# A change to a kernel

A Trainium2 kernel in raw Bass. Each change is traced through the code before it is run; then its result is given, and at the end why.

## The inputs

From the reference program:

~~~python
kernel_name = 'mk_sandwich_d1_jaxref_r4_2e9ffb'
_drawn_inputs = setup_inputs
def setup_inputs(seed: int=0):
    np.random.seed(seed)
    _w = jnp.asarray
    def _L0_attn_setup():
        import math
        import jax, jax.numpy as jnp
        import numpy as np
        N_HEADS = 16
        D_EMBED = 256
        key = jax.random.key(seed)
        ks = jax.random.split(key, 5)
        b, l, d = (2, 512, D_EMBED)
        return {'x': jax.random.normal(ks[0], (b, l, d), dtype=jnp.float32), 'w_in': jax.random.normal(ks[1], (3 * d, d), dtype=jnp.float32) * 0.02, 'b_in': jax.random.normal(ks[2], (3 * d,), dtype=jnp.float32) * 0.02, 'w_out': jax.random.normal(ks[3], (d, d), dtype=jnp.float32) * 0.02, 'b_out': jax.random.normal(ks[4], (d,), dtype=jnp.float32) * 0.02}
    _L0_attn_in = _L0_attn_setup()
    def _L0_ffn_setup():
        import jax, jax.numpy as jnp
        import numpy as np
        B, S, D, F, E, R = (4, 512, 256, 1024, 8, 4)
        key = jax.random.key(seed)
        ks = jax.random.split(key, 8)
        s_in = 1.0 / np.sqrt(D)
        s_ff = 1.0 / np.sqrt(F)
        return {'hidden_states': jax.random.normal(ks[0], (B, S, D), jnp.float32), 'gate_W': jax.random.normal(ks[1], (E, D), jnp.float32) * s_in, 'gate_b': jnp.zeros((E,), jnp.float32), 'wi_W': jax.random.normal(ks[2], (F, D), jnp.float32) * s_in, 'wi_b': jnp.zeros((F,), jnp.float32), 'wo_W': jax.random.normal(ks[3], (D, F), jnp.float32) * s_ff, 'wo_b': jnp.zeros((D,), jnp.float32), 'lora_A': jax.random.normal(ks[4], (E, R, D), jnp.float32) * s_in, 'lora_B': jax.random.normal(ks[5], (E, F, R), jnp.float32) * 0.02}
    _L0_ffn_in = _L0_ffn_setup()
    _d = {'L0_attn_x': _L0_attn_in['x'], 'L0_attn_w_in': _L0_attn_in['w_in'], 'L0_attn_b_in': _L0_attn_in['b_in'], 'L0_attn_w_out': _L0_attn_in['w_out'], 'L0_attn_b_out': _L0_attn_in['b_out'], 'L0_ffn_gate_W': _L0_ffn_in['gate_W'], 'L0_ffn_gate_b': _L0_ffn_in['gate_b'], 'L0_ffn_wi_W': _L0_ffn_in['wi_W'], 'L0_ffn_wi_b': _L0_ffn_in['wi_b'], 'L0_ffn_wo_W': _L0_ffn_in['wo_W'], 'L0_ffn_wo_b': _L0_ffn_in['wo_b'], 'L0_ffn_lora_A': _L0_ffn_in['lora_A'], 'L0_ffn_lora_B': _L0_ffn_in['lora_B']}
    _x0 = _d['L0_attn_x']
    _d['L0_attn_x'] = jax.random.normal(jax.random.fold_in(jax.random.key(seed), 1), (8, 512, 256), dtype=_x0.dtype)
    del _x0
    return _d
def setup_inputs(seed=0):
    import zlib
    import numpy as np
    out = dict(_drawn_inputs(seed))
    spreads = {'L0_ffn_gate_b': (0.0, 0.1), 'L0_ffn_wi_b': (0.0, 0.1), 'L0_ffn_wo_b': (0.0, 0.1)}
    factors = {}
    for name, (base, spread) in spreads.items():
        noise = np.random.default_rng([zlib.crc32(name.encode()), seed]).standard_normal(out[name].shape)
        drawn = base * np.exp(spread * noise) if base else spread * noise
        out[name] = jnp.asarray(drawn.astype(out[name].dtype))
    for name, factor in factors.items():
        out[name] = (out[name] * factor).astype(out[name].dtype)
    return out
~~~

## The kernel

This version passes the check below. Parts that the changes do not touch are left out, as marked.

~~~python
from contextlib import ExitStack
import numpy as np
import concourse.bass as bass
from concourse import mybir
F32 = mybir.dt.float32
F32R = mybir.dt.float32r
BF16 = mybir.dt.bfloat16
ALU = mybir.AluOpType
ACT = mybir.ActivationFunctionType
AX_X = mybir.AxisListType.X
B, L, D, H, F, E, R = 8, 512, 256, 16, 1024, 8, 4
NT = L // 128
EPS = 1e-5
PIECES = 5
XB = 4
PAIRS = 32
NS = 6
GATE_STEPS = 16
BV, BO, BW = slice(0, 256), slice(256, 512), slice(512, 768)
ALL, HALVES = (0, 1, 2, 3), ((0, 1), (2, 3))
def flat(ap):
    return ap.rearrange("p a b -> p (a b)")
def sandwich(nc, x, wqk, wv, bqk, wout, wgate, wi, lora, wib, wo, brows, bg, ident, out):
    with ExitStack() as ctx:
        def sb(name, shape, dt=F32):
            return ctx.enter_context(nc.sbuf_tensor(name, shape, dt))
        def sem(name):
            return ctx.enter_context(nc.semaphore(name))
        ps = [ctx.enter_context(nc.psum_tensor(f"ps{i}", [128, 512], F32)) for i in range(NS)]
        pu = [ctx.enter_context(nc.psum_tensor(f"pu{i}", [128, 512], F32)) for i in range(8 - NS)]
        xb = sb("xb", [128, XB, NT, D])
        xn = sb("xn", [128, NT, D])
        xnT = sb("xnT", [128, 2, 2, L], F32R)
        qk = sb("qk", [128, 4, 2, L], F32R)
        stack = sb("stack", [128, PIECES, 2, 2, L], F32R)
        vo = sb("vo", [128, 2, NT, D])
        oT = sb("oT", [128, 2, L])
        y = sb("y", [128, NT, D])
        y2 = sb("y2", [128, NT, D])
# ... lines 40 to 44 left out
        wi_r = sb("wi_r", [128, 2, 2, F], F32R)
        wo_r = sb("wo_r", [128, 2, 8, D], F32R)
        lb_r = sb("lb_r", [98, F], F32R)
        br_r = sb("br_r", [3, 768], BF16)
        wout_s = sb("wout_s", [128, 2, D])
        bqk_s = sb("bqk_s", [128, 4])
        wg_s = sb("wg_s", [128, 2, 40])
        bg_s = sb("bg_s", [40, 1])
        id_s = sb("id_s", [128, 128])
        ones_r = sb("ones_r", [3, 128], BF16)
        halves = sb("halves", [128, NT])
        w8 = sb("w8", [128, NT, E])
        nmax = sb("nmax", [128, 8])
# ... lines 58 to 70 left out
        wqk_st = flat(oT[:]).rearrange("p (c m) -> p c m", c=2)
        wv_st = y[:, 0:2, :]
        rows_st = flat(y2[0:1, 0:3, :])
        rest = y2[0:1, 3, :]
        rows23 = flat(vo[0:1, 0]).bitcast(BF16).rearrange("p (a b) -> p a b", a=2)
        wi_st = flat(vo[:, 1, :, :])
        wo_st = xb[:, 2:4].rearrange("p x t d -> p (x t d)").rearrange("p (f d) -> p f d", f=8)
        lst = flat(y2[0:98])
# ... lines 79 to 83 left out
        bg_loaded, wout_loaded, lora_loaded, rows_moved = sem("bg_l"), sem("wout_l"), sem("lora_l"), sem("rows_m")
        lora_moved = sem("lora_m")
        stacked = [sem(f"stacked{i}") for i in range(PIECES)]
        stored = [sem(f"stored{i}") for i in range(XB + 1)]
        const_set, rows_split = sem("const_set"), sem("rows_split")
        qk_split, v_split = sem("qk_split"), sem("v_split")
        late_high, late_low = sem("late_high"), sem("late_low")
        scored, maxed, exped = sem("scored"), sem("maxed"), sem("exped")
# ... lines 92 to 105 left out
        def tensor(e):
            turn = [0]
            def take(unit, signal, value):
                while turn[0] % len(banks) in filling:
                    turn[0] += 1
# ... lines 111 to 123 left out
            def pair(g):
                if g >= B * PAIRS:
                    return
                piece, t, c = g // 8, g % 8 // 2, g % 2
                if g % 8 == 0:
                    e.wait_ge(stacked[piece % PIECES], 128 * (piece // PIECES + 1))
                for p in range(2):
                    i = 2 * g + p
                    st = stack[64 * p:64 * p + 64, piece % PIECES]
                    if i >= NS:
                        e.wait_ge(exped, i - NS + 1)
                    e.matmul(ps[i % NS][:], st[:, 0, c, t * 128:(t + 1) * 128], st[:, 1, c, :], start=True,
                             stop=True).then_inc(scored, 1)
            def transposes(bank, src, c):
                for t in range(NT):
                    p = e.transpose(bank[:, t * 128:(t + 1) * 128], src[:, t, c * 128:(c + 1) * 128], id_s[:])
                return p
            def x_t(b, c):
                if here(b):
                    bank = banks[take(("xnT", b, c), xnT_low, 2 * b + c + 1)]
                    e.wait_ge(normed[0], 4 * b + 4)
                    transposes(bank, xn, c).then_inc(xnT_ps, 1)
            def q_k(b, m):
                if here(b):
                    bank = banks[take(("qk", b, m), qk_low, 4 * b + m + 1)]
                    if m == 0:
                        e.wait_ge(xnT_low, 2 * b + 2)
                    three(bank[:], lambda a, k: wqk_r[:, a, k, m * 128:(m + 1) * 128], lambda a, k: xnT[:, a, k, :],
                          (0, 1), True, True).then_inc(qk_ps, 1)
            def value(b, u):
                if here(b):
                    bank = banks[take(("v", b, u), v_here, 2 * b + u + 1)]
                    for k in range(2):
                        t = 2 * u + k
                        o = bank[:, k * 256:(k + 1) * 256]
                        three(o, lambda a, c: xnT[:, a, c, t * 128:(t + 1) * 128], lambda a, c: wv_r[:, a, c, :],
                              (0, 1), True, False)
                        p = e.matmul(o, ones_r[:], br_r[:, BV], start=False, stop=True)
                    p.then_inc(v_ps, 1)
            def o_t(b, c):
                if here(b):
                    bank = banks[take(("oT", b, c), oT_here, 2 * b + c + 1)]
                    e.wait_ge(scaled, 4 * b + 4)
                    transposes(bank, vo[:, b % 2], c).then_inc(oT_ps, 1)
            def project(b, u):
                if here(b):
                    bank = banks[take(("y", b, u), y_here, 2 * b + u + 1)]
                    e.wait_ge(oT_here, 2 * b + 2)
                    for k in range(2):
                        t = 2 * u + k
                        o = bank[:, k * 256:(k + 1) * 256]
                        for c in range(2):
                            e.matmul(o, oT[:, c, t * 128:(t + 1) * 128], wout_s[:, c, :], start=c == 0, stop=False)
                        p = e.matmul(o, ones_r[:], br_r[:, BO], start=False, stop=True)
                    p.then_inc(y_ps, 1)
            def y_t(b, c):
                if here(b):
                    bank = banks[take(("yT", b, c), yT_low, 2 * b + c + 1)]
                    e.wait_ge(normed[2], 4 * b + 4)
                    transposes(bank, y, c).then_inc(yT_ps, 1)
            def gate(b):
                if here(b):
                    bank = banks[take(("gate", b), gT_here, b + 1)]
                    e.wait_ge(yT_low, 2 * b + 2)
                    three(bank[0:40, :], lambda a, c: wg_r[:, a, c, :], lambda a, c: yT[:, a, c, :], (0, 1), True,
                          True).then_inc(gate_ps, 1)
            def gate_t(b):
                if here(b):
                    bank = banks[take(("gs", b), gated, GATE_STEPS * b + 1)]
                    e.wait_ge(gT_here, b + 1)
                    for t in range(NT):
                        p = e.transpose(bank[:, t * 40:(t + 1) * 40], gT[:, t * 128:(t + 1) * 128], id_s[0:40, 0:40])
                    p.then_inc(gs_ps, 1)
            def masked_t(b):
                if here(b):
                    bank = banks[take(("lt", b), lt_here, b + 1)]
                    e.wait_ge(gated, GATE_STEPS * b + GATE_STEPS)
                    for t in range(NT):
                        p = e.transpose(bank[0:98, t * 128:(t + 1) * 128], ms[:, t, :], id_s[:])
                    p.then_inc(lt_ps, 1)
            def f1(b, f):
                if here(b):
                    bank = banks[take(("f1", b, f), f1_low, 8 * b + f + 1)]
                    three(bank[:], lambda a, c: wi_r[:, a, c, f * 128:(f + 1) * 128], lambda a, c: yT[:, a, c, :],
                          (0, 1), True, False)
                    if f == 0:
                        e.wait_ge(lt_here, b + 1)
                    e.matmul(bank[:], lb_r[:, f * 128:(f + 1) * 128], lt_r[:], start=False, stop=True).then_inc(f1_ps, 1)
            def f2(b, t, part):
                if here(b):
                    u, k = divmod(t, 2)
# ... lines 215 to 228 left out
            e.wait_ge(qk_split, 5)
            q_k(0, 0), q_k(0, 1), q_k(0, 2), q_k(0, 3)
            e.wait_ge(v_split, 2)
            e.wait_ge(rows_moved, 32)
            e.wait_ge(const_set, 11)
            value(0, 0), value(0, 1)
            pair(0), pair(1)
            for b in range(B):
                def slot(s):
                    pair(PAIRS * b + s + 2)
                if b == 1:
                    e.wait_ge(wout_loaded, 16)
                    e.wait_ge(late_low, 11)
                    e.wait_ge(lora_moved, 16)
                slot(0), f1(b - 2, 5)
                slot(1), f1(b - 2, 6)
                slot(2), f1(b - 2, 7)
                slot(3), o_t(b - 1, 0)
                slot(4), o_t(b - 1, 1)
                slot(5), x_t(b + 1, 0)
                slot(6), project(b - 1, 0)
                slot(7), project(b - 1, 1)
                slot(8), x_t(b + 1, 1)
                slot(9), q_k(b + 1, 0)
                slot(10), q_k(b + 1, 1)
                slot(11), q_k(b + 1, 2)
                slot(12), q_k(b + 1, 3)
                slot(13), f2(b - 2, 0, 0)
                slot(14), f2(b - 2, 0, 1)
                slot(15), f2(b - 2, 1, 0)
                slot(16), f2(b - 2, 1, 1), y_t(b - 1, 0)
                slot(17)
                slot(18), y_t(b - 1, 1)
                slot(19), f2(b - 2, 2, 0)
                slot(20), gate(b - 1)
                slot(21), f2(b - 2, 2, 1)
                slot(22), gate_t(b - 1), f2(b - 2, 3, 0)
                slot(23), f2(b - 2, 3, 1)
                slot(24), value(b + 1, 0)
                slot(25), value(b + 1, 1)
                slot(26), masked_t(b - 1)
                slot(27), f1(b - 1, 0)
                slot(28), f1(b - 1, 1)
                slot(29), f1(b - 1, 2)
                slot(30), f1(b - 1, 3)
                slot(31), f1(b - 1, 4)
            b = B - 1
            f1(b - 1, 5), f1(b - 1, 6), f1(b - 1, 7)
            for bank in ps:
                held[len(banks)] = (exped, 2 * PAIRS * B)
                banks.append(bank)
# ... lines 280 to 289 left out
        def scalar(e):
            def pair(g):
                b, k = divmod(g, PAIRS)
                j, t, c = k // 8, k % 8 // 2, k % 2
                for p in range(2):
                    i = 2 * g + p
                    h = 8 * c + 2 * j + p
                    if b >= 2 and k == 0 and p == 0:
                        e.wait_ge(ratioed, 2 * (b - 2) + 2)
                    e.wait_ge(maxed, i + 1)
                    e.activation(ps[i % NS][:], ps[i % NS][:], ACT.Exp, bias=nmax[:, i % 8:i % 8 + 1],
                                 accum_out=ssum[:, b % 2, t, h:h + 1]).then_inc(exped, 1)
            def x_t(b, c):
                if here(b):
                    e.wait_ge(xnT_ps, 2 * b + c + 1)
                    e.activation(xnT[:, 0, c], bank_of["xnT", b, c][:], ACT.Copy).then_inc(xnT_high, 1)
            def q_k(b, m):
                if here(b):
                    if m == 0 and b:
                        for piece in range(4 * b - 4, 4 * b):
                            e.wait_ge(stacked[piece % PIECES], 128 * (piece // PIECES + 1))
                    e.wait_ge(qk_ps, 4 * b + m + 1)
                    e.activation(qk[:, m // 2 * 2, m % 2], bank_of["qk", b, m][:], ACT.Identity,
                                 bias=bqk_s[:, m:m + 1]).then_inc(qk_high, 1)
            def value(b, u):
                if here(b):
                    e.wait_ge(v_ps, 2 * b + u + 1)
                    e.activation(flat(vo[:, b % 2, 2 * u:2 * u + 2, :]), bank_of["v", b, u][:],
                                 ACT.Copy).then_inc(v_here, 1)
            def o_t(b, c):
                if here(b):
                    e.wait_ge(oT_ps, 2 * b + c + 1)
                    e.activation(oT[:, c, :], bank_of["oT", b, c][:], ACT.Copy).then_inc(oT_here, 1)
            def project(b, u):
                if here(b):
                    e.wait_ge(y_ps, 2 * b + u + 1)
                    e.activation(flat(y[:, 2 * u:2 * u + 2, :]), bank_of["y", b, u][:], ACT.Copy).then_inc(y_here, 1)
            def y_t(b, c):
                if here(b):
                    e.wait_ge(yT_ps, 2 * b + c + 1)
                    e.activation(yT[:, 0, c], bank_of["yT", b, c][:], ACT.Copy).then_inc(yT_high, 1)
            def gate(b):
                if here(b):
                    e.wait_ge(gate_ps, b + 1)
                    e.activation(gT, bank_of["gate", b][0:40, :], ACT.Identity, bias=bg_s[:, 0:1]).then_inc(gT_here, 1)
            def gate_exp(b):
                if here(b):
                    e.wait_ge(gated, GATE_STEPS * b + 3)
                    e.activation(g8[:, 1], g8[:, 0], ACT.Exp).then_inc(gate_exped, 1)
            def masked_t(b):
                if here(b):
                    e.wait_ge(lt_ps, b + 1)
                    e.activation(lt_r[:], bank_of["lt", b][0:98, :], ACT.Copy).then_inc(lt_here, 1)
            def f1(b, f):
                if here(b):
                    e.wait_ge(f1_ps, 8 * b + f + 1)
                    e.activation(inter[:, 0, f, :], bank_of["f1", b, f][:], ACT.Relu).then_inc(f1_high, 1)
            def f2(b, u):
                if here(b):
                    e.wait_ge(f2_ps, 2 * b + u + 1)
                    if b and u == 0:
                        e.wait_ge(added[3], 4 * b)
                    e.activation(flat(y2[:, 2 * u:2 * u + 2, :]), bank_of["f2", b, u][:], ACT.Copy).then_inc(y2_here, 1)
            def high(to, of, loaded, n):
                e.wait_ge(loaded, n)
                e.activation(to, of, ACT.Copy).then_inc(late_high, 1)
            def half(i):
                return slice(512 * i, 512 * i + 512)
# ... lines 358 to 360 left out
            e.wait_ge(bqk_loaded, 16)
            e.wait_ge(qk_split, 5)
            q_k(0, 0), q_k(0, 1), q_k(0, 2), q_k(0, 3)
            e.wait_ge(rows_moved, 32)
            value(0, 0), value(0, 1)
            for b in range(B):
                def slot(s):
                    pair(PAIRS * b + s)
                    if b == 0 and s == 0:
                        high(wg_r[:, 0], wg_s[:], wg_loaded, 16)
                    if b == 0 and 1 <= s < 5:
                        high(wo_r[:, 0, 2 * s - 2:2 * s], wo_st[:, 2 * s - 2:2 * s], wo_loaded, 16)
                    if b == 0 and 7 <= s < 9:
                        high(wi_r[:, 0, 1, half(s - 7)], wi_st[:, half(s - 7)], wi_loaded, 32)
                    if b == 0 and 15 <= s < 17:
                        high(lb_r[:, half(s - 15)], lst[:, half(s - 15)], lora_loaded, 32)
                if b == 1:
                    e.wait_ge(bg_loaded, 16)
                slot(0), f1(b - 2, 4)
                slot(1), f1(b - 2, 5)
                slot(2), f1(b - 2, 6)
                slot(3), f1(b - 2, 7)
                slot(4), o_t(b - 1, 0)
                slot(5), o_t(b - 1, 1)
                slot(6), x_t(b + 1, 0)
                slot(7), project(b - 1, 0)
                slot(8), project(b - 1, 1)
                slot(9), x_t(b + 1, 1)
                slot(10), q_k(b + 1, 0)
                slot(11), q_k(b + 1, 1)
                slot(12), q_k(b + 1, 2)
                slot(13), q_k(b + 1, 3)
                slot(14)
                slot(15)
                slot(16)
                slot(17), f2(b - 2, 0), y_t(b - 1, 0)
                slot(18)
                slot(19), y_t(b - 1, 1)
                slot(20)
                slot(21), gate(b - 1)
                slot(22)
                slot(23)
                slot(24), f2(b - 2, 1), gate_exp(b - 1)
                if b == 0:
                    e.wait_ge(late_low, 9)
                slot(25), value(b + 1, 0)
                slot(26), value(b + 1, 1)
                slot(27), masked_t(b - 1)
                slot(28), f1(b - 1, 0)
                slot(29), f1(b - 1, 1)
                slot(30), f1(b - 1, 2)
                slot(31), f1(b - 1, 3)
            b = B - 1
            for f in range(4, 8):
                f1(b - 1, f)
            o_t(b, 0), o_t(b, 1)
            project(b, 0), project(b, 1)
# ... lines 418 to 423 left out
        def vector(e):
            def pair(g):
                if g < B * PAIRS:
                    for i in (2 * g, 2 * g + 1):
                        e.wait_ge(scored, i + 1)
                        e.tensor_reduce(nmax[:, i % 8:i % 8 + 1], ps[i % NS][:], AX_X, ALU.max,
                                        negate=True).then_inc(maxed, 1)
            def low(to, bank, high, signal):
                e.tensor_tensor(to, bank[:], high.bitcast(F32), ALU.subtract).then_inc(signal, 1)
            def x_t(b, c):
                if here(b):
                    e.wait_ge(xnT_high, 2 * b + c + 1)
                    low(xnT[:, 1, c], bank_of["xnT", b, c], xnT[:, 0, c], xnT_low)
            def q_k(b, m):
                if here(b):
                    e.wait_ge(qk_high, 4 * b + m + 1)
                    e.scalar_tensor_tensor(qk[:, m // 2 * 2 + 1, m % 2], bank_of["qk", b, m][:], bqk_s[:, m:m + 1],
                                           qk[:, m // 2 * 2, m % 2].bitcast(F32), ALU.add,
                                           ALU.subtract).then_inc(qk_low, 1)
            def y_t(b, c):
                if here(b):
                    e.wait_ge(yT_high, 2 * b + c + 1)
                    low(yT[:, 1, c], bank_of["yT", b, c], yT[:, 0, c], yT_low)
            def f1(b, f):
                if here(b):
                    e.wait_ge(f1_high, 8 * b + f + 1)
                    e.scalar_tensor_tensor(inter[:, 1, f, :], bank_of["f1", b, f][:], 0.0,
                                           inter[:, 0, f, :].bitcast(F32), ALU.max, ALU.subtract).then_inc(f1_low, 1)
            def tile_stats(i, n, src, t):
                e.bn_stats(st6[n][:, t, :], src[:, t, :]).then_inc(stats[i], 1)
            def whole_stats(i, n, b, ts):
                e.wait_ge(stats[i], 8 * b + (4 if ts[0] else 0) + len(ts))
                for t in ts:
                    e.bn_aggr(mv[n][:, t, :], st6[n][:, t, :]).then_inc(stats[i], 1)
            def x_stats(b):
                if here(b):
                    e.wait_ge(x_loaded[b % XB], 16 * (b // XB + 1))
                    if b:
                        e.wait_ge(normed[0], 4 * b)
                    for t in ALL:
                        tile_stats(0, 0, xb[:, b % XB], t)
                    whole_stats(0, 0, b, ALL)
            def y_stats(b, ts=ALL):
                if here(b):
                    for t in ts:
                        if t % 2 == 0:
                            e.wait_ge(y_here, 2 * b + t // 2 + 1)
                        tile_stats(1, 1, y, t)
                    whole_stats(1, 1, b, ts)
            def sum_stats(b, ts=ALL):
                if here(b):
                    for t in ts:
                        e.wait_ge(added[1], 4 * b + t + 1)
                        tile_stats(2, 1, xb[:, b % XB], t)
                    whole_stats(2, 1, b, ts)
            def y2_stats(b, ts=ALL):
                if here(b):
                    for t in ts:
                        if t % 2 == 0:
                            e.wait_ge(y2_here, 2 * b + t // 2 + 1)
                        tile_stats(3, 2, y2, t)
                    whole_stats(3, 2, b, ts)
            def ratio(b):
                if here(b):
                    e.wait_ge(exped, 2 * PAIRS * (b + 1))
                    if b:
                        e.wait_ge(scaled, 4 * b)
                    e.reciprocal(srec[:], ssum[:, b % 2]).then_inc(ratioed, 1)
                    e.wait_ge(ratioed, 2 * b + 1)
                    e.tensor_tensor(sone[:], ssum[:, b % 2], srec[:], ALU.mult).then_inc(ratioed, 1)
            def wide(i):
                return g1[:, i, :].unsqueeze(2).to_broadcast([128, NT, E])
            def gate_1(b):
                if here(b):
                    n = GATE_STEPS * b
                    lg = gs[:, :, 0:8]
                    e.wait_ge(gs_ps, b + 1)
                    e.tensor_copy(flat(gs[:]), bank_of["gs", b][:, 0:160]).then_inc(gated, 1)
                    e.wait_ge(gated, n + 1)
                    e.tensor_reduce(g1[:, 0, :], lg, AX_X, ALU.max).then_inc(gated, 1)
                    e.wait_ge(gated, n + 2)
                    e.tensor_tensor(g8[:, 0], lg, wide(0), ALU.subtract).then_inc(gated, 1)
            def gate_2(b):
                if here(b):
                    n = GATE_STEPS * b
                    e.wait_ge(gate_exped, b + 1)
                    e.tensor_reduce(g1[:, 1, :], g8[:, 1], AX_X, ALU.add).then_inc(gated, 1)
                    e.wait_ge(gated, n + 4)
                    e.reciprocal(g1[:, 2, :], g1[:, 1, :]).then_inc(gated, 1)
                    e.wait_ge(gated, n + 5)
                    e.tensor_tensor(g8[:, 2], g8[:, 1], wide(2), ALU.mult).then_inc(gated, 1)
                    e.wait_ge(gated, n + 6)
                    e.tensor_reduce(g1[:, 3, :], g8[:, 2], AX_X, ALU.max).then_inc(gated, 1)
            def gate_3(b):
                if here(b):
                    n = GATE_STEPS * b
                    e.wait_ge(gated, n + 7)
                    e.tensor_tensor(g8[:, 3], g8[:, 2], wide(3), ALU.is_equal).then_inc(gated, 1)
                    e.wait_ge(gated, n + 8)
                    e.tensor_tensor(g8[:, 4], g8[:, 3], w8[:], ALU.mult).then_inc(gated, 1)
                    e.wait_ge(gated, n + 9)
                    e.tensor_reduce(g1[:, 4, :], g8[:, 4], AX_X, ALU.max).then_inc(gated, 1)
                    e.wait_ge(gated, n + 10)
                    e.tensor_tensor(g8[:, 5], g8[:, 4], wide(4), ALU.is_equal).then_inc(gated, 1)
            def gate_4(b):
                if here(b):
                    n = GATE_STEPS * b
                    mlf = ml[:].rearrange("p t e r -> p t (e r)")
                    e.wait_ge(gated, n + 11)
                    e.tensor_tensor(ml[:], gs[:, :, 8:40].rearrange("p t (e r) -> p t e r", e=E),
                                    g8[:, 5].unsqueeze(3).to_broadcast([128, NT, E, R]), ALU.mult).then_inc(gated, 1)
                    e.wait_ge(gated, n + 12)
                    e.tensor_copy(mh[:], mlf).then_inc(gated, 1)
                    if b:
                        e.wait_ge(lt_ps, b)
                    e.wait_ge(gated, n + 13)
                    for k in range(2):
                        e.tensor_copy(ms[:, :, 32 * k:32 * k + 32], mh[:].bitcast(F32)).then_inc(gated, 1)
                    e.tensor_tensor(ms[:, :, 64:96], mlf, mh[:].bitcast(F32), ALU.subtract).then_inc(gated, 1)
            def norm(i, n, dst, src, b, ts):
                e.wait_ge(rstd[i], 3 * b + 3 if ts[0] == 0 else 3 * b + 6)
                for t in ts:
# ... lines 546 to 551 left out
            def late(to, whole, high, n):
                e.wait_ge(late_high, n)
                e.tensor_tensor(to, whole, high.bitcast(F32), ALU.subtract).then_inc(late_low, 1)
            def half(i):
                return slice(512 * i, 512 * i + 512)
            x_stats(0)
            e.wait_ge(wqk_loaded, 16)
            for i, (lo, hi, k) in enumerate(((0, 256, 0.25), (256, 512, 1.0))):
                e.tensor_scalar(wqk_r[:, 0, :, lo:hi], wqk_st[:, :, lo:hi], k, None, ALU.mult).then_inc(qk_split, 1)
                e.wait_ge(qk_split, 2 * i + 1)
                e.scalar_tensor_tensor(wqk_r[:, 1, :, lo:hi], wqk_st[:, :, lo:hi], k,
                                       wqk_r[:, 0, :, lo:hi].bitcast(F32), ALU.mult, ALU.subtract).then_inc(qk_split, 1)
            e.wait_ge(bqk_loaded, 16)
            e.tensor_scalar(bqk_s[:, 0:2], bqk_s[:, 0:2], 0.25, None, ALU.mult).then_inc(qk_split, 1)
# ... lines 566 to 569 left out
            e.wait_ge(v_split, 1)
            e.tensor_tensor(wv_r[:, 1], wv_st, wv_r[:, 0].bitcast(F32), ALU.subtract).then_inc(v_split, 1)
            q_k(0, 0), q_k(0, 1), q_k(0, 2), q_k(0, 3)
            for i in range(2):
                late(wi_r[:, 1, 0, half(i)], wi_st[:, half(i)], wi_r[:, 0, 0, half(i)], i + 1)
            pair(0)
            for b in range(B):
                def slot(s):
# ... lines 578 to 586 left out
                    if b == 0 and s == 17:
                        e.wait_ge(late_high, 11)
                        e.tensor_tensor(rl, lst[96:97], lb_r[96:97].bitcast(F32), ALU.subtract).then_inc(late_low, 1)
                    if b == 0 and s == 18:
                        e.tensor_tensor(lb_r[32:64], lst[32:64], lb_r[32:64].bitcast(F32),
                                        ALU.subtract).then_inc(late_low, 1)
                f1(b - 2, 3), slot(0), ratio(b - 1)
                f1(b - 2, 4), slot(1), x_stats(b + 1)
                f1(b - 2, 5), slot(2)
                f1(b - 2, 6), slot(3)
                f1(b - 2, 7), slot(4)
                slot(5)
                slot(6)
                x_t(b + 1, 0), slot(7)
                slot(8), y_stats(b - 1)
                slot(9)
                x_t(b + 1, 1), slot(10)
                q_k(b + 1, 0), slot(11)
                q_k(b + 1, 1), slot(12)
                q_k(b + 1, 2), slot(13), sum_stats(b - 1)
                q_k(b + 1, 3), slot(14)
                slot(15)
                slot(16)
                slot(17)
                y_t(b - 1, 0), slot(18)
                slot(19)
                y_t(b - 1, 1), slot(20)
                slot(21)
                slot(22)
                slot(23), gate_1(b - 1)
                slot(24)
                gate_2(b - 1), slot(25), gate_3(b - 1)
                gate_4(b - 1), slot(26), y2_stats(b - 2)
                slot(27)
                slot(28)
                f1(b - 1, 0), slot(29)
                f1(b - 1, 1), slot(30)
                f1(b - 1, 2), slot(31)
            b = B - 1
            f1(b - 1, 3)
            ratio(b)
            for f in range(4, 8):
                f1(b - 1, f)
            y_stats(b, HALVES[0]), y_stats(b, HALVES[1])
            for ts in HALVES:
# ... lines 632 to 643 left out
        def pool(e):
            def spread(i, n, b, ts=ALL):
# ... lines 646 to 652 left out
                return k + 3
            def norm(i, n, dst, src, b):
                e.wait_ge(rstd[i], spread(i, n, b))
                for t in ALL:
# ... lines 657 to 662 left out
            def x_norm(b):
                if here(b):
                    if b:
                        e.wait_ge(xnT_ps, 2 * b)
                    norm(0, 0, xn, xb[:, b % XB], b)
# ... lines 668 to 681 left out
            def y2_norm(b):
                if here(b):
                    norm(3, 2, y2, y2, b), add(3, y2, b)
            e.memset(ones_r[:], 1.0).then_inc(const_set, 1)
            e.memset(halves[:], -0.5).then_inc(const_set, 1)
            for i in range(E):
                e.memset(w8[:, :, i:i + 1], float(E - i)).then_inc(const_set, 1)
            e.memset(ms[:, :, 96:98], 1.0).then_inc(const_set, 1)
            e.wait_ge(const_set, 11)
            x_norm(0)
            e.wait_ge(rows_loaded, 16)
            for i in range(3):
                n = slice(256 * i, 256 * i + 256)
                e.tensor_copy(br_r[0:1, n], rows_st[:, n]).then_inc(rows_split, 1)
                e.wait_ge(rows_split, 4 * i + 1)
                e.tensor_tensor(rest, rows_st[:, n], br_r[0:1, n], ALU.subtract).then_inc(rows_split, 1)
                e.wait_ge(rows_split, 4 * i + 2)
                e.tensor_copy(rows23[:, 0, n], rest).then_inc(rows_split, 1)
                e.wait_ge(rows_split, 4 * i + 3)
                e.tensor_tensor(rows23[:, 1, n], rest, rows23[:, 0, n], ALU.subtract).then_inc(rows_split, 1)
                e.wait_ge(rows_split, 4 * i + 4)
            for b in range(B):
                scale(b - 1)
                x_norm(b + 1)
# ... lines 706 to 716 left out
        def sync(e):
            def load_x(b):
                if here(b):
                    if b >= XB:
                        e.wait_ge(stored[b % XB], 16 * (b // XB))
                    e.dma_start(xb[:, b % XB], x[b].rearrange("(t p) d -> p t d", p=128)).then_inc(x_loaded[b % XB], 16)
            def stacks(b, j):
                if here(b):
                    piece = 4 * b + j
                    ring = piece % PIECES
                    e.wait_ge(qk_low, 4 * b + 4)
                    if piece >= PIECES:
                        e.wait_ge(scored, 16 * (piece - PIECES) + 16)
                    for p in range(2):
                        for t in range(4):
                            qa, ka, s = t // 2, 2 + t % 2, 2 * j + p
                            dst = stack[64 * p + t:64 * p + 64:4, ring].rearrange("p q c l -> p q (c l)")
                            src = qk[s:128:8, qa:ka + 1:ka - qa].rearrange("p q c l -> p q (c l)")
                            e.dma_start(dst.bitcast(F32), src.bitcast(F32)).then_inc(stacked[ring], 16)
            def store(b):
                if here(b):
                    e.wait_ge(added[3], 4 * b + 4)
                    e.dma_start(out[b].rearrange("(t p) d -> p t d", p=128), xb[:, b % XB]).then_inc(stored[b % XB], 16)
# ... lines 740 to 743 left out
            e.dma_start(wv_st, wv).then_inc(wv_loaded, 16)
            e.dma_start(rows_st, brows).then_inc(rows_loaded, 16)
            load_x(1)
            e.dma_start(wo_st, wo).then_inc(wo_loaded, 16)
            e.dma_start(wi_st, wi[:, 0, :]).then_inc(wi_loaded, 16)
            e.dma_start(wg_s[:], wgate).then_inc(wg_loaded, 16)
            e.dma_start(bg_s[:], bg).then_inc(bg_loaded, 16)
            e.dma_start(wout_s[:], wout).then_inc(wout_loaded, 16)
            e.wait_ge(rows_split, 12)
            for i in range(2):
                e.dma_start(br_r[i + 1:i + 2, :], rows23[:, i, 0:768]).then_inc(rows_moved, 16)
            stacks(0, 0)
            e.wait_ge(late_low, 2)
            e.dma_start(wi_st, wi[:, 1, :]).then_inc(wi_loaded, 16)
            e.dma_start(lst[0:96], lora).then_inc(lora_loaded, 16)
            e.dma_start(lst[96:98], wib).then_inc(lora_loaded, 16)
            stacks(0, 1), stacks(0, 2), stacks(0, 3)
            e.wait_ge(late_low, 7)
            load_x(2), load_x(3)
            e.wait_ge(late_low, 11)
            e.dma_start(lb_r[97:98].bitcast(F32), rl.bitcast(F32)).then_inc(lora_moved, 16)
            for b in range(B):
                stacks(b + 1, 0), stacks(b + 1, 1), stacks(b + 1, 2), stacks(b + 1, 3)
                store(b - 2), load_x(b + 2 if b >= 2 else B)
            store(B - 2)
            b = B - 1
            for i, (t, n) in enumerate(((2, slice(0, 2)), (4, slice(2, 4)))):
                e.wait_ge(added[3], 4 * b + t)
# ... lines 772 to 778 left out
        def _(e):
            tensor(e)
# ... lines 781 to 792 left out
def kernel(L0_attn_x, L0_attn_w_in, L0_attn_b_in, L0_attn_w_out, L0_attn_b_out, L0_ffn_gate_W, L0_ffn_gate_b,
# ... lines 794 to 823 left out
    for name, a in ins.items():
        a = np.ascontiguousarray(a)
        arrays["in_" + name] = a
        aps.append(nc.dram_tensor("in_" + name, a.shape, mybir.dt.from_np(a.dtype), kind="ExternalInput").ap())
    aps.append(nc.dram_tensor("out_y", (B, L, D), F32, kind="ExternalOutput").ap())
# ... lines 829 to 832 left out
~~~

## The check

Each version is built for the chip and then run in the instruction-level simulator with its race detector on. The run must end, and the outputs must be finite and agree with the reference within bounds. A version can fail by a data race, a semaphore race, a deadlock, NaN or inf, wrong values, a read of memory that it has not written, or a refusal by the build. The simulator fills memory that was never written with NaN and refuses most reads of bytes that still belong to an earlier tile. The race detector takes semaphore waits and drains, with what follows from them, as order. Queue order serves between TensorE's matmuls and transposes, except in the row-tile case below; on another engine it does not order a compute instruction's write after an earlier compute instruction's read, whatever the distance. It also counts as data races, when nothing orders them, two engines on one PSUM bank and 32-partition quadrant, reads included; two matmuls from different row tiles of one tiling mode into one bank and quadrant; and two Pool instructions in which different Q7 cores both read or both write the same 16 partitions, the cores being counted from each operand's start partition. A wait on an engine's compute instruction covers its earlier compute instructions. Most reads of SBUF or PSUM bytes last written under another tensor's name are refused, padding included.

## Change 1, to the kernel above

~~~diff
--- before.py
+++ after.py
@@ -4,18 +4,18 @@
 from concourse import mybir
 F32 = mybir.dt.float32
 F32R = mybir.dt.float32r
-BF16 = mybir.dt.bfloat16
 ALU = mybir.AluOpType
 ACT = mybir.ActivationFunctionType
 AX_X = mybir.AxisListType.X
 B, L, D, H, F, E, R = 8, 512, 256, 16, 1024, 8, 4
 NT = L // 128
 EPS = 1e-5
-PIECES = 5
+PIECES = 3
 XB = 4
 PAIRS = 32
 NS = 6
 GATE_STEPS = 16
+CONSTS = 12
 BV, BO, BW = slice(0, 256), slice(256, 512), slice(512, 768)
 ALL, HALVES = (0, 1, 2, 3), ((0, 1), (2, 3))
 def flat(ap):
@@ -32,7 +32,7 @@
         xn = sb("xn", [128, NT, D])
         xnT = sb("xnT", [128, 2, 2, L], F32R)
         qk = sb("qk", [128, 4, 2, L], F32R)
-        stack = sb("stack", [128, PIECES, 2, 2, L], F32R)
+        stack = sb("stack", [128, PIECES, 3, 2, L], F32R)
         vo = sb("vo", [128, 2, NT, D])
         oT = sb("oT", [128, 2, L])
         y = sb("y", [128, NT, D])
@@ -45,13 +45,13 @@
         wi_r = sb("wi_r", [128, 2, 2, F], F32R)
         wo_r = sb("wo_r", [128, 2, 8, D], F32R)
         lb_r = sb("lb_r", [98, F], F32R)
-        br_r = sb("br_r", [3, 768], BF16)
+        br_r = sb("br_r", [128, 768], F32R)
         wout_s = sb("wout_s", [128, 2, D])
         bqk_s = sb("bqk_s", [128, 4])
         wg_s = sb("wg_s", [128, 2, 40])
         bg_s = sb("bg_s", [40, 1])
         id_s = sb("id_s", [128, 128])
-        ones_r = sb("ones_r", [3, 128], BF16)
+        ones_r = sb("ones_r", [128, 128], F32R)
         halves = sb("halves", [128, NT])
         w8 = sb("w8", [128, NT, E])
         nmax = sb("nmax", [128, 8])
@@ -71,8 +71,7 @@
         wqk_st = flat(oT[:]).rearrange("p (c m) -> p c m", c=2)
         wv_st = y[:, 0:2, :]
         rows_st = flat(y2[0:1, 0:3, :])
-        rest = y2[0:1, 3, :]
-        rows23 = flat(vo[0:1, 0]).bitcast(BF16).rearrange("p (a b) -> p a b", a=2)
+        rows_low = flat(vo[0:1, 0])[:, 0:768].bitcast(F32R)
         wi_st = flat(vo[:, 1, :, :])
         wo_st = xb[:, 2:4].rearrange("p x t d -> p (x t d)").rearrange("p (f d) -> p f d", f=8)
         lst = flat(y2[0:98])
@@ -85,7 +84,7 @@
         lora_moved = sem("lora_m")
         stacked = [sem(f"stacked{i}") for i in range(PIECES)]
         stored = [sem(f"stored{i}") for i in range(XB + 1)]
-        const_set, rows_split = sem("const_set"), sem("rows_split")
+        const_set, rows_split, zeroed = sem("const_set"), sem("rows_split"), sem("zeroed")
         qk_split, v_split = sem("qk_split"), sem("v_split")
         late_high, late_low = sem("late_high"), sem("late_low")
         scored, maxed, exped = sem("scored"), sem("maxed"), sem("exped")
@@ -129,10 +128,10 @@
                     e.wait_ge(stacked[piece % PIECES], 128 * (piece // PIECES + 1))
                 for p in range(2):
                     i = 2 * g + p
-                    st = stack[64 * p:64 * p + 64, piece % PIECES]
                     if i >= NS:
                         e.wait_ge(exped, i - NS + 1)
-                    e.matmul(ps[i % NS][:], st[:, 0, c, t * 128:(t + 1) * 128], st[:, 1, c, :], start=True,
+                    st = stack[:, piece % PIECES]
+                    e.matmul(ps[i % NS][:], st[:, 1 - p, c, t * 128:(t + 1) * 128], st[:, 2, c, :], start=True,
                              stop=True).then_inc(scored, 1)
             def transposes(bank, src, c):
                 for t in range(NT):
@@ -229,9 +228,10 @@
             e.wait_ge(qk_split, 5)
             q_k(0, 0), q_k(0, 1), q_k(0, 2), q_k(0, 3)
             e.wait_ge(v_split, 2)
-            e.wait_ge(rows_moved, 32)
-            e.wait_ge(const_set, 11)
+            e.wait_ge(rows_moved, 16)
+            e.wait_ge(const_set, CONSTS)
             value(0, 0), value(0, 1)
+            e.wait_ge(zeroed, 2 * PIECES)
             pair(0), pair(1)
             for b in range(B):
                 def slot(s):
@@ -240,40 +240,41 @@
                     e.wait_ge(wout_loaded, 16)
                     e.wait_ge(late_low, 11)
                     e.wait_ge(lora_moved, 16)
-                slot(0), f1(b - 2, 5)
-                slot(1), f1(b - 2, 6)
-                slot(2), f1(b - 2, 7)
-                slot(3), o_t(b - 1, 0)
-                slot(4), o_t(b - 1, 1)
-                slot(5), x_t(b + 1, 0)
-                slot(6), project(b - 1, 0)
-                slot(7), project(b - 1, 1)
-                slot(8), x_t(b + 1, 1)
-                slot(9), q_k(b + 1, 0)
-                slot(10), q_k(b + 1, 1)
-                slot(11), q_k(b + 1, 2)
-                slot(12), q_k(b + 1, 3)
-                slot(13), f2(b - 2, 0, 0)
-                slot(14), f2(b - 2, 0, 1)
-                slot(15), f2(b - 2, 1, 0)
-                slot(16), f2(b - 2, 1, 1), y_t(b - 1, 0)
-                slot(17)
-                slot(18), y_t(b - 1, 1)
-                slot(19), f2(b - 2, 2, 0)
-                slot(20), gate(b - 1)
-                slot(21), f2(b - 2, 2, 1)
-                slot(22), gate_t(b - 1), f2(b - 2, 3, 0)
-                slot(23), f2(b - 2, 3, 1)
-                slot(24), value(b + 1, 0)
-                slot(25), value(b + 1, 1)
-                slot(26), masked_t(b - 1)
-                slot(27), f1(b - 1, 0)
-                slot(28), f1(b - 1, 1)
-                slot(29), f1(b - 1, 2)
-                slot(30), f1(b - 1, 3)
-                slot(31), f1(b - 1, 4)
+                slot(0), f1(b - 2, 3)
+                slot(1), f1(b - 2, 4)
+                slot(2), f1(b - 2, 5)
+                slot(3), o_t(b - 1, 0), o_t(b - 1, 1)
+                slot(4), f1(b - 2, 6)
+                slot(5), project(b - 1, 0)
+                slot(6), project(b - 1, 1)
+                slot(7), f1(b - 2, 7)
+                slot(8), x_t(b + 1, 0)
+                slot(9)
+                slot(10), x_t(b + 1, 1)
+                slot(11), f2(b - 2, 0, 0)
+                slot(12), f2(b - 2, 0, 1)
+                slot(13), q_k(b + 1, 0)
+                slot(14), q_k(b + 1, 1)
+                slot(15), q_k(b + 1, 2)
+                slot(16), q_k(b + 1, 3)
+                slot(17), f2(b - 2, 1, 0), y_t(b - 1, 0)
+                slot(18), f2(b - 2, 1, 1)
+                slot(19), y_t(b - 1, 1)
+                slot(20), f2(b - 2, 2, 0)
+                slot(21), gate(b - 1)
+                slot(22), f2(b - 2, 2, 1)
+                slot(23), gate_t(b - 1), f2(b - 2, 3, 0)
+                slot(24), f2(b - 2, 3, 1)
+                slot(25), value(b + 1, 0)
+                slot(26), value(b + 1, 1)
+                slot(27)
+                slot(28), masked_t(b - 1)
+                slot(29), f1(b - 1, 0)
+                slot(30), f1(b - 1, 1)
+                slot(31), f1(b - 1, 2)
             b = B - 1
-            f1(b - 1, 5), f1(b - 1, 6), f1(b - 1, 7)
+            for f in range(3, 8):
+                f1(b - 1, f)
             for bank in ps:
                 held[len(banks)] = (exped, 2 * PAIRS * B)
                 banks.append(bank)
@@ -361,7 +362,7 @@
             e.wait_ge(bqk_loaded, 16)
             e.wait_ge(qk_split, 5)
             q_k(0, 0), q_k(0, 1), q_k(0, 2), q_k(0, 3)
-            e.wait_ge(rows_moved, 32)
+            e.wait_ge(rows_moved, 16)
             value(0, 0), value(0, 1)
             for b in range(B):
                 def slot(s):
@@ -376,42 +377,42 @@
                         high(lb_r[:, half(s - 15)], lst[:, half(s - 15)], lora_loaded, 32)
                 if b == 1:
                     e.wait_ge(bg_loaded, 16)
-                slot(0), f1(b - 2, 4)
-                slot(1), f1(b - 2, 5)
-                slot(2), f1(b - 2, 6)
-                slot(3), f1(b - 2, 7)
-                slot(4), o_t(b - 1, 0)
-                slot(5), o_t(b - 1, 1)
-                slot(6), x_t(b + 1, 0)
-                slot(7), project(b - 1, 0)
-                slot(8), project(b - 1, 1)
-                slot(9), x_t(b + 1, 1)
-                slot(10), q_k(b + 1, 0)
-                slot(11), q_k(b + 1, 1)
-                slot(12), q_k(b + 1, 2)
-                slot(13), q_k(b + 1, 3)
-                slot(14)
-                slot(15)
-                slot(16)
-                slot(17), f2(b - 2, 0), y_t(b - 1, 0)
-                slot(18)
-                slot(19), y_t(b - 1, 1)
-                slot(20)
-                slot(21), gate(b - 1)
-                slot(22)
+                slot(0), f1(b - 2, 2)
+                slot(1), f1(b - 2, 3)
+                slot(2), f1(b - 2, 4)
+                slot(3), f1(b - 2, 5)
+                slot(4), o_t(b - 1, 0), o_t(b - 1, 1)
+                slot(5), f1(b - 2, 6)
+                slot(6), project(b - 1, 0)
+                slot(7), project(b - 1, 1)
+                slot(8), f1(b - 2, 7)
+                slot(9), x_t(b + 1, 0)
+                slot(10)
+                slot(11), x_t(b + 1, 1)
+                slot(12)
+                slot(13)
+                slot(14), q_k(b + 1, 0)
+                slot(15), q_k(b + 1, 1)
+                slot(16), q_k(b + 1, 2)
+                slot(17), q_k(b + 1, 3)
+                slot(18), y_t(b - 1, 0)
+                slot(19), f2(b - 2, 0)
+                slot(20), y_t(b - 1, 1)
+                slot(21)
+                slot(22), gate(b - 1)
                 slot(23)
-                slot(24), f2(b - 2, 1), gate_exp(b - 1)
+                slot(24)
+                slot(25), f2(b - 2, 1), gate_exp(b - 1)
                 if b == 0:
                     e.wait_ge(late_low, 9)
-                slot(25), value(b + 1, 0)
-                slot(26), value(b + 1, 1)
-                slot(27), masked_t(b - 1)
-                slot(28), f1(b - 1, 0)
-                slot(29), f1(b - 1, 1)
-                slot(30), f1(b - 1, 2)
-                slot(31), f1(b - 1, 3)
+                slot(26), value(b + 1, 0)
+                slot(27), value(b + 1, 1)
+                slot(28)
+                slot(29), masked_t(b - 1)
+                slot(30), f1(b - 1, 0)
+                slot(31), f1(b - 1, 1)
             b = B - 1
-            for f in range(4, 8):
+            for f in range(2, 8):
                 f1(b - 1, f)
             o_t(b, 0), o_t(b, 1)
             project(b, 0), project(b, 1)
@@ -554,6 +555,9 @@
                 e.tensor_tensor(to, whole, high.bitcast(F32), ALU.subtract).then_inc(late_low, 1)
             def half(i):
                 return slice(512 * i, 512 * i + 512)
+            for i in range(PIECES):
+                e.memset(flat(stack[0:64, i, 0]).bitcast(F32), 0.0).then_inc(zeroed, 1)
+                e.memset(flat(stack[64:128, i, 1]).bitcast(F32), 0.0).then_inc(zeroed, 1)
             x_stats(0)
             e.wait_ge(wqk_loaded, 16)
             for i, (lo, hi, k) in enumerate(((0, 256, 0.25), (256, 512, 1.0))):
@@ -590,42 +594,42 @@
                     if b == 0 and s == 18:
                         e.tensor_tensor(lb_r[32:64], lst[32:64], lb_r[32:64].bitcast(F32),
                                         ALU.subtract).then_inc(late_low, 1)
-                f1(b - 2, 3), slot(0), ratio(b - 1)
-                f1(b - 2, 4), slot(1), x_stats(b + 1)
-                f1(b - 2, 5), slot(2)
-                f1(b - 2, 6), slot(3)
-                f1(b - 2, 7), slot(4)
+                f1(b - 2, 1), slot(0), ratio(b - 1)
+                f1(b - 2, 2), slot(1)
+                f1(b - 2, 3), slot(2)
+                f1(b - 2, 4), slot(3)
+                f1(b - 2, 5), slot(4), x_stats(b + 1)
                 slot(5)
-                slot(6)
-                x_t(b + 1, 0), slot(7)
+                f1(b - 2, 6), slot(6)
+                slot(7)
                 slot(8), y_stats(b - 1)
-                slot(9)
-                x_t(b + 1, 1), slot(10)
-                q_k(b + 1, 0), slot(11)
-                q_k(b + 1, 1), slot(12)
-                q_k(b + 1, 2), slot(13), sum_stats(b - 1)
-                q_k(b + 1, 3), slot(14)
-                slot(15)
-                slot(16)
-                slot(17)
-                y_t(b - 1, 0), slot(18)
-                slot(19)
-                y_t(b - 1, 1), slot(20)
-                slot(21)
+                f1(b - 2, 7), slot(9)
+                x_t(b + 1, 0), slot(10)
+                slot(11)
+                x_t(b + 1, 1), slot(12)
+                slot(13)
+                sum_stats(b - 1), slot(14)
+                q_k(b + 1, 0), slot(15)
+                q_k(b + 1, 1), slot(16)
+                q_k(b + 1, 2), slot(17)
+                q_k(b + 1, 3), slot(18)
+                y_t(b - 1, 0), slot(19)
+                slot(20)
+                y_t(b - 1, 1), slot(21)
                 slot(22)
-                slot(23), gate_1(b - 1)
-                slot(24)
-                gate_2(b - 1), slot(25), gate_3(b - 1)
-                gate_4(b - 1), slot(26), y2_stats(b - 2)
-                slot(27)
+                slot(23)
+                slot(24), gate_1(b - 1)
+                slot(25)
+                gate_2(b - 1), slot(26), gate_3(b - 1)
+                gate_4(b - 1), slot(27), y2_stats(b - 2)
                 slot(28)
-                f1(b - 1, 0), slot(29)
-                f1(b - 1, 1), slot(30)
-                f1(b - 1, 2), slot(31)
+                slot(29)
+                slot(30)
+                f1(b - 1, 0), slot(31)
             b = B - 1
-            f1(b - 1, 3)
+            f1(b - 1, 1)
             ratio(b)
-            for f in range(4, 8):
+            for f in range(2, 8):
                 f1(b - 1, f)
             y_stats(b, HALVES[0]), y_stats(b, HALVES[1])
             for ts in HALVES:
@@ -682,24 +686,21 @@
             def y2_norm(b):
                 if here(b):
                     norm(3, 2, y2, y2, b), add(3, y2, b)
-            e.memset(ones_r[:], 1.0).then_inc(const_set, 1)
+            e.memset(ones_r[:].bitcast(F32), 1.0).then_inc(const_set, 1)
+            e.memset(br_r[:].bitcast(F32), 0.0).then_inc(const_set, 1)
             e.memset(halves[:], -0.5).then_inc(const_set, 1)
             for i in range(E):
                 e.memset(w8[:, :, i:i + 1], float(E - i)).then_inc(const_set, 1)
             e.memset(ms[:, :, 96:98], 1.0).then_inc(const_set, 1)
-            e.wait_ge(const_set, 11)
+            e.wait_ge(const_set, CONSTS)
             x_norm(0)
             e.wait_ge(rows_loaded, 16)
             for i in range(3):
                 n = slice(256 * i, 256 * i + 256)
                 e.tensor_copy(br_r[0:1, n], rows_st[:, n]).then_inc(rows_split, 1)
-                e.wait_ge(rows_split, 4 * i + 1)
-                e.tensor_tensor(rest, rows_st[:, n], br_r[0:1, n], ALU.subtract).then_inc(rows_split, 1)
-                e.wait_ge(rows_split, 4 * i + 2)
-                e.tensor_copy(rows23[:, 0, n], rest).then_inc(rows_split, 1)
-                e.wait_ge(rows_split, 4 * i + 3)
-                e.tensor_tensor(rows23[:, 1, n], rest, rows23[:, 0, n], ALU.subtract).then_inc(rows_split, 1)
-                e.wait_ge(rows_split, 4 * i + 4)
+                e.wait_ge(rows_split, 2 * i + 1)
+                e.tensor_tensor(rows_low[:, n], rows_st[:, n], br_r[0:1, n].bitcast(F32),
+                                ALU.subtract).then_inc(rows_split, 1)
             for b in range(B):
                 scale(b - 1)
                 x_norm(b + 1)
@@ -730,7 +731,8 @@
                     for p in range(2):
                         for t in range(4):
                             qa, ka, s = t // 2, 2 + t % 2, 2 * j + p
-                            dst = stack[64 * p + t:64 * p + 64:4, ring].rearrange("p q c l -> p q (c l)")
+                            dst = stack[64 * p + t:64 * p + 64:4, ring, 1 - p:3:1 + p].rearrange(
+                                "p q c l -> p q (c l)")
                             src = qk[s:128:8, qa:ka + 1:ka - qa].rearrange("p q c l -> p q (c l)")
                             e.dma_start(dst.bitcast(F32), src.bitcast(F32)).then_inc(stacked[ring], 16)
             def store(b):
@@ -749,22 +751,22 @@
             e.dma_start(wg_s[:], wgate).then_inc(wg_loaded, 16)
             e.dma_start(bg_s[:], bg).then_inc(bg_loaded, 16)
             e.dma_start(wout_s[:], wout).then_inc(wout_loaded, 16)
-            e.wait_ge(rows_split, 12)
-            for i in range(2):
-                e.dma_start(br_r[i + 1:i + 2, :], rows23[:, i, 0:768]).then_inc(rows_moved, 16)
+            e.wait_ge(rows_split, 6)
+            e.dma_start(br_r[1:2].bitcast(F32), rows_low.bitcast(F32)).then_inc(rows_moved, 16)
             stacks(0, 0)
             e.wait_ge(late_low, 2)
             e.dma_start(wi_st, wi[:, 1, :]).then_inc(wi_loaded, 16)
             e.dma_start(lst[0:96], lora).then_inc(lora_loaded, 16)
             e.dma_start(lst[96:98], wib).then_inc(lora_loaded, 16)
-            stacks(0, 1), stacks(0, 2), stacks(0, 3)
+            stacks(0, 1), stacks(0, 2)
             e.wait_ge(late_low, 7)
             load_x(2), load_x(3)
             e.wait_ge(late_low, 11)
             e.dma_start(lb_r[97:98].bitcast(F32), rl.bitcast(F32)).then_inc(lora_moved, 16)
             for b in range(B):
-                stacks(b + 1, 0), stacks(b + 1, 1), stacks(b + 1, 2), stacks(b + 1, 3)
+                stacks(b, 3), stacks(b + 1, 0), stacks(b + 1, 1)
                 store(b - 2), load_x(b + 2 if b >= 2 else B)
+                stacks(b + 1, 2)
             store(B - 2)
             b = B - 1
             for i, (t, n) in enumerate(((2, slice(0, 2)), (4, slice(2, 4)))):
~~~

### Trace

**1. Hunks in order.**
- The `BF16` alias goes; `PIECES` 5→3; `CONSTS = 12` is added.
- `stack` is now `[128, 3, 3, 2, 512]` F32R.
- `br_r` is `[128, 768]` F32R and `ones_r` is `[128, 128]` F32R.
- `rest` and `rows23` give way to `rows_low` over `vo[0:1, 0]`.
- Semaphore `zeroed` is new.
- Score matmuls use K=128 with query slot `1 - p` and key slot 2.
- Waits: `rows_moved` 32→16, `const_set` 11→`CONSTS`, `zeroed` 6.
- Slot tables of tensor, scalar and vector are reordered. Scalar `q_k(b + 1, m)` moves from slots 10–13 to 14–17.
- Vector gains six memsets of `stack`; Pool gains a memset of `br_r` and a shorter row split.
- Sync: `dst` slices `1 - p:3:1 + p`, one `br_r` DMA, and `stacks(0, 3)` moves from before `wait_ge(late_low, 7)` into the loop as `stacks(b, 3)`. `stacks(b + 1, 2)` moves behind `store`/`load_x`.

**2. Space.** `stack` was 5·8192 = 40960 B per partition and is now 3·12288 = 36864. `br_r` grows by 1536 and `ones_r` by 256. The net is −2304 B.

**3. Stack layout.** For p=0, `1:3:1` gives slots 1 and 2 on partitions 0–63. For p=1, `0:3:2` gives slots 0 and 2 on partitions 64–127. The memsets zero slot 0 on 0–63 and slot 1 on 64–127, so they share no byte with the DMAs. The matmul for p=0 reads slot 1, with the query on the upper half and zeros on 64–127; p=1 is the mirror image. Keys fill slot 2 on all 128 partitions. Each piece gets 8 DMAs × 16 = 128, which is the value awaited. `zeroed` reaches 6, awaited before `pair(0)`. Nothing is left unwritten.

**4. Bias rows.** `const_set` receives 1 (ones) + 1 (br_r) + 1 (halves) + 8 + 1 = 12 = `CONSTS`. Each of three trips increments `rows_split` twice, giving 6, the value sync awaits. Row 1 of `br_r` is written by DMA after that, hence after the Pool memset. Does scalar's `value(0, 0)` overwrite `vo[:, 0]` while the DMA reads `rows_low`? It waits for `rows_moved` 16, the full increment of the one DMA; the Trainium skill's DMA page says that only the full 16 means all data has landed. `ones_r.T @ br_r` sums row 0, row 1 and 126 zero rows, so the value is right. `lst` overwrites `rows_st` only after `rows_split` 6, which is past the last read of it.

**5. Ring reuse in a middle trip.** At b=2 sync runs `stacks(2, 3)`, `stacks(3, 0)`, `stacks(3, 1)`, `store(0)`, `load_x(4)`, `stacks(3, 2)`. Piece 13 waits for `scored` 16·10+16 = 176, the end of piece 10 (local pairs 16–23), issued by tensor slot 21. Piece 14 waits for 192, tensor slot 29, and is first used at local pair 16 of batch 3, tensor slot 14. Piece 14 queues behind `store(0)`, which needs `added[3]` 4, fed by `y2_stats(0)` after vector slot 27. No printed line makes that depend on piece 14.

**6. PSUM banks.** How `take` skips a filling bank is partly left out. If an f2 holds one of the two banks over slots 11–18, `q_k` runs on the other alone. Tensor `q_k(b + 1, 1)` at slot 14 then needs vector's low for m=0, placed before vector `slot(15)`. That position needs scores which tensor issued earlier. No cycle appears here.

**7. First batch: who needs piece 3, and when?** Scalar's `q_k(b, m)` has

`if m == 0 and b:` / `for piece in range(4 * b - 4, 4 * b):` / `e.wait_ge(stacked[piece % PIECES], 128 * (piece // PIECES + 1))`

In loop trip b=0, `slot(14), q_k(b + 1, 0)` calls `q_k(1, 0)`. It waits for pieces 0, 1, 2 and 3. Piece 3 maps to `stacked[0]` ≥ 128·(3//3+1) = 256. Piece 0 supplies 128; the other 128 come only from `stacks(0, 3)` or a later piece on that ring, which sync issues later still.

**8. What does `stacks(0, 3)` wait for?** Sync now issues only `stacks(0, 1), stacks(0, 2)` before

`e.wait_ge(late_low, 7)`, `load_x(2), load_x(3)`, `e.wait_ge(late_low, 11)`, then the `lora_moved` DMA, then the loop with `stacks(b, 3)`.

So piece 3 sits behind `late_low` 11 on sync's queue.

**9. Who brings `late_low` to 11?** The weights split by high and low number: two `wi` halves in the prologue (`late(wi_r[:, 1, 0, half(i)], ...)`), one for `wg`, four for `wo`, two more for `wi`. That makes 9, which agrees with scalar's `wait_ge(late_low, 9)`. The last two are the vector lines at `s == 17` (`rl`) and `s == 18` (`lb_r[32:64]`). Vector lines 578–586 are left out, but the count agrees with the printed waits. The `s == 17` line is preceded by `e.wait_ge(late_high, 11)`.

**10. Who brings `late_high` to 11?** Scalar's `high` calls: `wg` at s=0 (1), `wo` at s=1–4 (4), `wi` at s=7, 8 (2), `lb_r` at `15 <= s < 17` (2). That is 9 printed calls. Lines 358–360 are left out; the prologue's `late(..., i + 1)` waits imply two there, for a total of 11. The last two come from scalar slots 15 and 16.

**11. Does the loop close?** Scalar stands after its pair of slot 14, in `q_k(1, 0)`, waiting for `stacked[0]` 256. Its instructions for slots 15 and 16 lie behind that wait on its own queue. The chain is: scalar slot 14 → piece 3 → sync past `late_low` 11 → vector s=17 past `late_high` 11 → scalar slots 15 and 16. Could another engine stack piece 3 or raise `late_high`? The `stacked` increments appear only in sync's `stacks`, and `high` belongs to scalar. In the kernel before the change, `stacks(0, 3)` came ahead of both `late_low` waits and needed no LoRA work, so scalar's wait could be met.

**12. Remaining places.** Tensor advances until `exped` is missing, vector until `scored` is missing or s=17, and Pool waits on their results; none can free scalar. The vector order of ratio, x, y, sum and y2 statistics is kept. Use of `BF16` in unseen lines cannot be checked.

**13. Weighing.** The layout, zeros, bias rows and space hold. The cycle of step 11 depends on queue order and counts alone, so it occurs on every schedule in batch 0, before any output is stored. No earlier fault was found. The forecast is a deadlock: scalar should stop at `q_k(1, 0)` waiting for piece 3.

Verdict before the run: it deadlocks (chance of passing: 3 in 100).

### Result

The version deadlocked.

~~~text
DeadlockException: Deadlock detected!
simulate(): machine quiescent with 56 timeline(s) still parked — deadlock:
  core 0 I-224: parked on SemWait { wait: SyncWait { sync_type: semaphore, id: 153, ant_name: Some("qk_low"), wait_mode: sem_ge_imm, wait_value: Some(5), wait_reg: None }, receive_overhead_ns: 29 }
~~~

## Trying a fix

Steps 7 to 11 found this fault. The message's `qk_low` 5 is 4·1+0+1, which only vector's `q_k(1, 0)` supplies; likely tensor is parked on it, reusing that bank. Piece 3 must be issued before sync waits for `late_low` 11, without disturbing later pieces.

~~~diff
--- before.py
+++ after.py
@@ -759,5 +759,5 @@
             e.dma_start(lst[0:96], lora).then_inc(lora_loaded, 16)
             e.dma_start(lst[96:98], wib).then_inc(lora_loaded, 16)
-            stacks(0, 1), stacks(0, 2)
+            stacks(0, 1), stacks(0, 2), stacks(0, 3)
             e.wait_ge(late_low, 7)
             load_x(2), load_x(3)
@@ -765,7 +765,7 @@
             e.dma_start(lb_r[97:98].bitcast(F32), rl.bitcast(F32)).then_inc(lora_moved, 16)
             for b in range(B):
-                stacks(b, 3), stacks(b + 1, 0), stacks(b + 1, 1)
+                stacks(b + 1, 0), stacks(b + 1, 1)
                 store(b - 2), load_x(b + 2 if b >= 2 else B)
-                stacks(b + 1, 2)
+                stacks(b + 1, 2), stacks(b + 1, 3)
             store(B - 2)
             b = B - 1
~~~

Piece 3 now needs only `scored` 16, from pair 7 at tensor slot 5. That needs `exped` 10, which scalar reaches at slot 4, ahead of `q_k(1, 0)`. The later pieces keep their order, and each is still issued once. The loads of x for batches 2 and 3 now queue behind `scored` 16, which needs neither. The remaining risk is a race or bank cycle in the reordered slots or left-out lines, hidden so far by the early stop. Chance of passing: 77 in 100.

The patched version passed the check.

The run confirms that nothing the early stop hid fails the check; the patched version was not run on a chip. The patch cures the fault. The second edit only regroups the loop so that piece 3 is not issued twice, and no run tested either edit alone. The patch puts `load_x(2), load_x(3)` behind `scored` 16; the printed lines do not show whether `late_low` 7 could come before that anyway. That tensor is the parked engine is inferred from the arguments that `q_k` passes to `take`, part of which is left out.

## Why change 1 failed

The rule comes from the code, from counts and queue order: an engine cannot supply what its own earlier wait needs, through however many other queues the need runs. In the earlier kernel scalar's wait for piece 3 (there `stacked[3]` 128, at slot 10) was safe because `stacks(0, 3)` preceded sync's waits for `late_low` 7 and 11. The Trainium skill's page on debugging hangs lists unsatisfiable semaphore waits as a cause, so a chip would hang too (not run).

The trace in hindsight. Steps 7 to 11 decided it.

Step 12 is false twice. "Tensor advances until `exped` is missing": tensor's `pair(17)` needs `exped` 30, which scalar's pairs 0 to 14 supply; tensor then stops at `qk_low` 5, likely in `take` for `q_k(1, 2)`. "vector until `scored` is missing or s=17": vector stops earlier, at `q_k(1, 0)` before `slot(15)`, on `qk_high` 5.

Steps 6, 9 and 10 rested partly on left-out lines. The patched version keeps the stack layout, bias rows, zeroing, slot tables and missing `BF16`, and it passed, so those doubts are settled for the check.

To carry over. When a DMA is moved behind a semaphore wait on its queue, or its consumer's wait is moved on another queue, list what must be issued to satisfy the waits that the DMA stands behind, and check that none of it sits after the consumer's wait.
